# A change to a kernel

A Trainium2 kernel in raw Bass. Each change is traced through the code before it is run; then its result is given, and at the end why.

## The inputs

From the reference program:

~~~python
kernel_name = 'mk_seq_postln_d2_jaxref_r8_9a7290'
~~~

The reference program's inputs, by name, type and shape:

~~~text
L0_attn_hidden_states: float32 [8, 512, 128]
L0_attn_Wq: float32 [128, 1024]
L0_attn_Wk: float32 [128, 1024]
L0_attn_Wv: float32 [128, 1024]
L0_attn_Wo: float32 [1024, 128]
L0_attn_rel_bias_table: float32 [32, 16]
L0_ffn_gate_W: float32 [128, 8]
L0_ffn_gate_b: float32 [8]
L0_ffn_W1: float32 [8, 128, 256]
L0_ffn_b1: float32 [8, 256]
L0_ffn_W2: float32 [8, 256, 128]
L0_ffn_b2: float32 [8, 128]
L0_ffn_ln_gamma: float32 [128]
L0_ffn_ln_beta: float32 [128]
L1_attn_qkv_w: float32 [128, 384]
L1_attn_qkv_b: float32 [384]
L1_attn_qn_scale: float32 [8]
L1_attn_qn_bias: float32 [8]
L1_attn_kn_scale: float32 [8]
L1_attn_kn_bias: float32 [8]
L1_attn_ttt_gate: float32 [128, 512]
L1_attn_ttt_val: float32 [128, 512]
L1_attn_ttt_proj: float32 [512, 128]
L1_attn_proj_w: float32 [128, 128]
L1_attn_proj_b: float32 [128]
L1_ffn_norm_weight: float32 [128]
L1_ffn_router_weight: float32 [16, 128]
L1_ffn_router_bias: float32 [16]
L1_ffn_fc1_weight: float32 [16, 512, 128]
L1_ffn_fc1_bias: float32 [16, 512]
L1_ffn_fc2_weight: float32 [16, 128, 512]
L1_ffn_fc2_bias: float32 [16, 128]
~~~

## The kernel

This version passes the check below. Parts that the changes do not touch are left out, as marked.

~~~python
from contextlib import ExitStack
import math
import numpy as np
import concourse.bass as bass
from concourse import mybir
from concourse.alu_op_type import AluOpType as ALU
F32 = mybir.dt.float32
F32R = mybir.dt.float32r
BF16 = mybir.dt.bfloat16
I32 = mybir.dt.int32
U32 = mybir.dt.uint32
ACT = mybir.ActivationFunctionType
AX = mybir.AxisListType
P = 128
D = 128
BATCH, SEQ = 8, 512
N_TOK = BATCH * SEQ
TILES = N_TOK // P
CHUNKS = N_TOK // 512
HEADS, D_KV = 16, 64
# ... lines 21 to 32 left out
class Core:
# ... lines 34 to 37 left out
    def sem(self, name):
        self.n += 1
        self.semaphores.append(self.nc.alloc_semaphore(f"{name}_{self.n}"))
        return self.semaphores[-1]
# ... lines 42 to 45 left out
    def sb(self, stack, name, shape, dt=F32):
        self.n += 1
        return stack.enter_context(self.nc.sbuf_tensor(f"{name}_{self.n}", shape, dt))
    def ps(self, stack, name, shape, dt=F32):
        self.n += 1
        return stack.enter_context(self.nc.psum_tensor(f"{name}_{self.n}", shape, dt))
def prepare(core, ins, keep):
# ... lines 53 to 56 left out
    PAIRS = HEADS // 2
    with ExitStack() as st:
# ... lines 59 to 62 left out
        wT = core.sb(st, "wT", [P, 2, 2, P])
        turned = [core.ps(st, f"turned{i}", [P, 4, P]) for i in range(2)]
        folded = [[core.ps(st, f"folded{i}{a}", [P, 4, P]) for a in range(2)] for i in range(2)]
        x_ps = [core.ps(st, f"xt_ps{i}", [P, 4, P]) for i in range(2)]
# ... lines 67 to 98 left out
        def _(pe):
# ... lines 100 to 105 left out
            def turn(r):
                if r >= 2:
                    pe.wait_ge(turn_copied, r - 1)
                for j, w in enumerate((wq, wk)):
                    mm = pe.transpose(turned[r % 2][:, j, :], w[:, r * P:(r + 1) * P], ident[:, :])
                mm.then_inc(turn_done, 1)
# ... lines 112 to 144 left out
        def _(dve):
            def turn(r):
                dve.wait_ge(turn_done, r + 1)
                if r >= 2:
                    dve.wait_ge(fold_done, r - 1)
                dve.tensor_copy(wT[:, r % 2, :, :], turned[r % 2][:, 0:2, :]).then_inc(turn_copied, 1)
# ... lines 151 to 213 left out
def attention(core, keep):
# ... lines 215 to 217 left out
    QT = SEQ // P
    ITEMS, PAIRS = HEADS * BATCH, HEADS // 2
    GROUP = 4
    GW = GROUP * D_KV
    with ExitStack() as st:
# ... lines 223 to 226 left out
        val = two("val", [P, QT, 2 * GW], F32R)
        ctxT = core.sb(st, "ctxT", [P, SEQ])
        negmax, total, inv = two("negmax", [P, QT]), two("total", [P, QT]), two("inv", [P, QT])
# ... lines 230 to 247 left out
        after = lambda n, k: not isinstance(n, int) or n >= k
# ... lines 249 to 271 left out
        def _(pe):
# ... lines 273 to 286 left out
            def step(n, b, h):
# ... lines 288 to 329 left out
                if turns:
# ... lines 331 to 333 left out
                    first = slot(hb // GROUP).start + hb % GROUP // 2 * P
# ... lines 335 to 347 left out
        def _(act):
# ... lines 349 to 356 left out
            def turn(back, c):
                act.wait_ge(turn_done, QT * back + c + 1)
                if c == 0 and after(back, 1):
                    act.wait_ge(ctx_done, back)
                act.copy(probT[0][:, c, :], turn_ps[c % 2][:, :]).then_inc(turned_hi, 1)
# ... lines 362 to 392 left out
        def _(dve):
# ... lines 394 to 401 left out
            def score(n, p, i, h):
                dve.wait_ge(score_done, QT * n + i + 1)
                dve.memset(carrier[0:1, i:i + 1], 0.0)
                first = i * P
# ... lines 406 to 445 left out
def layernorm(core, src, dst):
    nc = core.nc
    GROUPS, G = 4, TILES // 4
    ORDER = (0, 1, 3, 2)
    with ExitStack() as st:
        sq = [core.sb(st, f"ln_sq{i}", [P, G, D]) for i in range(2)]
        tot, var = core.sb(st, "ln_tot", [P, TILES]), core.sb(st, "ln_var", [P, TILES])
        std, inv = core.sb(st, "ln_std", [P, TILES]), core.sb(st, "ln_inv", [P, TILES])
        summed, meaned, centred, last_centred, squared, var_ready, var_eps, std_ready, inv_ready, scaled = (core.sem("ln_" + n) for n in (
# ... lines 455 to 508 left out
def flat(ap):
    return ap.rearrange("p a b -> p (a b)")
# ... lines 511 to 566 left out
def places_0(core, keep):
    nc = core.nc
    hot, top, source, weight, expert, home = (keep[k] for k in ("hot", "top", "source", "weight", "expert", "home"))
    R, S, K = 2, SLOT_TILES, SLOT_GROUPS
    with ExitStack() as st:
        ones, before = core.sb(st, "ones", [P, P]), core.sb(st, "before", [P, P])
# ... lines 573 to 584 left out
        ones_ready, const_ready, counted, did, tiled, weighed, turned_back = (core.sem(n) for n in (
# ... lines 586 to 589 left out
        def _(pool):
            iota = lambda out, pattern, mult: pool.iota(out, pattern=pattern, base=0, channel_multiplier=mult,
                                                        allow_small_or_imprecise_dtypes=True).then_inc(const_ready, 1)
            pool.memset(ones[:, :], 1.0).then_inc(ones_ready, 1)
            pool.wait_ge(ones_ready, 1)
            pool.affine_select(out=before[:, :], in_=ones[:, :], compare_op=ALU.is_gt, fill=0.0, base=0,
                               pattern=[[1, P]], channel_multiplier=-1).then_inc(const_ready, 1)
            pool.memset(carry_t[:, :, 0:1], 0.0).then_inc(const_ready, 1)
            pool.memset(carry_e[:, :, 0:1], 0.0).then_inc(const_ready, 1)
            pool.memset(carry_e[:, :, 1:], 1.0).then_inc(const_ready, 1)
# ... lines 600 to 607 left out
        def _(pe):
            pe.wait_ge(const_ready, 1)
# ... lines 610 to 622 left out
        def _(dve):
# ... lines 624 to 634 left out
            dve.wait_ge(const_ready, CONSTS)
# ... lines 636 to 672 left out
def experts_0(core, keep, i):
# ... lines 674 to 678 left out
    G, F, RING = PAIR, H_0 // P, 4
    GROUPS = SLOT_GROUPS
    with ExitStack() as st:
# ... lines 682 to 687 left out
        x_ps, h_ps, t_ps, y_ps = bank("x_ps"), bank("h_ps"), bank("t_ps"), bank("y_ps")
        names = ("one_ready", "ids_ready", "x_turned", "x_ready", "rest_ready", "h_done", "hs_ready", "h_turned", "hT_ready", "y_done", "y_ready", "row_ready")
        (one_ready, ids_ready, x_turned, x_ready, rest_ready, h_done, hs_ready, h_turned, hT_ready, y_done, y_ready, row_ready) = (core.sem(n) for n in names)
        gathered, sent = [core.sem(f"gathered{j}") for j in range(RING)], [core.sem(f"sent{j}") for j in range(RING)]
# ... lines 692 to 726 left out
        def _(pe):
            if i == 0:
                pe.wait_ge(keep["w_in"], 96)
            def step(n, p):
                if live(n):
                    pe.wait_ge(gathered[p], 16 * G * visits(n, p))
                    if again(n, 2):
                        pe.wait_ge(x_ready, n - 1)
# ... lines 735 to 738 left out
                if live(m):
                    e = expert_of(pe, m)
                    pe.wait_ge(x_ready, m + 1)
# ... lines 742 to 769 left out
        def _(act):
            def step(n, p):
                if live(n):
# ... lines 773 to 775 left out
                    act.copy(flat(xgT[p % 2][:, :, :]), x_ps[p % 2][:, 0:G * P]).then_inc(x_ready, 1)
                    if again(n, RING):
                        act.wait_ge(row_ready, n - RING + 1)
                    act.copy(rest[p][:, :, :], xg[p][:, :, IN_W - D:]).then_inc(rest_ready, 1)
# ... lines 780 to 828 left out
def finish_0(core, keep, gamma, beta):
    nc = core.nc
    x = keep["x"]
    GROUPS, G = 4, TILES // 4
    with ExitStack() as st:
# ... lines 834 to 836 left out
        mean, var, std, inv = ([core.sb(st, f"{n}{i}", [P, TILES]) for i in range(2)] for n in ("fmean", "fvar", "fstd", "finv"))
        did, finished = core.sem("fdid"), core.sem("finished")
        fetched = [core.sem(f"fetched{g}") for g in range(GROUPS)]
        centred, squared, var_ready, rooted, inv_ready = ([core.sem(f"{n}{i}") for i in range(2)] for n in (
# ... lines 841 to 851 left out
        def _(dve):
# ... lines 853 to 862 left out
            def variance(k, g):
                dve.wait_ge(squared[k], g + 1)
                then(dve.tensor_reduce(var[k][:, tiles[g]], sq[k][:, :, :], AX.X, ALU.add))
                dve.tensor_scalar(var[k][:, tiles[g]], var[k][:, tiles[g]], 1.0 / D, LN_EPS, ALU.mult, ALU.add).then_inc(var_ready[k], 1)
            def invert(k, g):
                dve.wait_ge(rooted[k], g + 1)
                dve.reciprocal(inv[k][:, tiles[g]], std[k][:, tiles[g]]).then_inc(inv_ready[k], 1)
            then(dve.tensor_tensor(plus[:, :, :], x[:, :, :], along(beta, TILES), ALU.add))
            for g in range(GROUPS + 1):
# ... lines 872 to 880 left out
                if g < GROUPS:
                    invert(0, g)
                    dve.wait_ge(inv_ready[0], g + 1)
# ... lines 884 to 888 left out
        def _(act):
            def square(k, g):
# ... lines 891 to 893 left out
                act.activation(sq[k][:, :, :], f[:, tiles[g], :], ACT.Square).then_inc(squared[k], 1)
            def root(k, g):
                act.wait_ge(var_ready[k], g + 1)
                act.activation(std[k][:, tiles[g]], var[k][:, tiles[g]], ACT.Sqrt).then_inc(rooted[k], 1)
            for g in range(GROUPS + 1):
# ... lines 899 to 904 left out
                if g >= 1:
                    act.wait_ge(inv_ready[1], g)
                    for t in range((g - 1) * G, g * G):
                        act.activation(x[:, t, :], f[:, t, :], ACT.Copy, scale=inv[1][:, t:t + 1]).then_inc(finished, 1)
# ... lines 909 to 911 left out
def ffn_0(core, ins, keep):
# ... lines 913 to 917 left out
    with ExitStack() as st:
# ... lines 919 to 925 left out
        keep["w_in"], keep["x_out"] = w_in, x_out = core.sem("w_in"), core.sem("x_out")
        keep["gw"], keep["gb"], keep["g_in"] = gw, gb, g_in = core.sb(st, "gw", [P, E_0]), core.sb(st, "gb", [P, E_0]), core.sem("g_in")
        with ExitStack() as ph:
            block = ph.enter_context(nc.Block())
            @block.sync
            def _(sp):
# ... lines 932 to 936 left out
                sp.dma_start(flat(b1[:, :, :]), ins["L0_ffn_b1"].rearrange("e h -> (e h)").partition_broadcast(P)).then_inc(w_in, 16)
                sp.dma_start(flat(b2[:, :, :]), ins["L0_ffn_b2"].rearrange("e d -> (e d)").partition_broadcast(P)).then_inc(w_in, 16)
# ... lines 939 to 949 left out
TTT_HEADS, HD = 16, 8
HID = 512
HC = HID // P
NS_A, NS_B, NS_C, NS_ITERS = 3.4445, -4.775, 2.0315, 5
LR, TTT_STEPS = 0.1, 2
def qkv(core, ins, keep):
    nc = core.nc
    xT, qk, v = keep["xT"], keep["qk"], keep["v"]
    GROUPS, G = 8, TILES // 8
    with ExitStack() as st:
# ... lines 960 to 962 left out
        norm = core.sb(st, "norm", [P, TILES, 2 * TTT_HEADS])
        inv = core.sb(st, "inv", [P, TILES, 2 * TTT_HEADS])
        qk_ps = [core.ps(st, f"qk_ps{i}", [P, SEQ]) for i in range(6)]
        v_ps = [core.ps(st, f"v_ps{i}", [P, SEQ]) for i in range(2)]
        laid, mm_done, biased, squared, summed, rooted, did_a, did_b = (core.sem(n) for n in (
            "laid", "mm_done", "biased", "squared", "summed", "rooted", "did_a", "did_b"))
        eps_done, inv_ready, v_biased = (core.sem(n) for n in ("eps_done", "inv_ready", "v_biased"))
        v_done, v_copied = core.sem("v_done"), core.sem("v_copied")
        block = st.enter_context(nc.Block())
        group = lambda g: slice(g * G, (g + 1) * G)
        def finish(eng, g, did):
            heads = qk[:, group(g), :].rearrange("p t (h d) -> p (t h) d", d=HD)
            wide = lambda v: v[:, group(g), :].rearrange("p t h -> p (t h)").unsqueeze(2).to_broadcast([P, G * 2 * TTT_HEADS, HD])
            eng.wait_ge(inv_ready, g + 1)
            eng.tensor_tensor(heads, heads, wide(inv), ALU.mult).then_inc(did, 1)
# ... lines 978 to 993 left out
        def _(dve):
            dve.wait_ge(p_in, 96)
            for g in range(GROUPS + 2):
# ... lines 997 to 1001 left out
                if k >= 0:
                    dve.wait_ge(rooted, k + 1)
                    dve.tensor_scalar(norm[:, group(k), :], norm[:, group(k), :], 1e-6, None, ALU.add).then_inc(eps_done, 1)
                    dve.wait_ge(eps_done, k + 1)
                    dve.reciprocal(inv[:, group(k), :], norm[:, group(k), :]).then_inc(inv_ready, 1)
                k = g - 1
                if 0 <= k < GROUPS:
                    dve.wait_ge(squared, k + 1)
                    dve.tensor_reduce(norm[:, group(k), :], sq[k % 2][:, :, :].rearrange("p t (h d) -> p t h d", d=HD),
                                      AX.X, ALU.add).then_inc(summed, 1)
# ... lines 1012 to 1016 left out
        def _(act):
            for g in range(GROUPS + 1):
                if g < GROUPS:
# ... lines 1020 to 1022 left out
                    act.activation(sq[g % 2][:, :, :], qk[:, group(g), :], ACT.Square).then_inc(squared, 1)
                if g < GROUPS:
                    act.wait_ge(v_done, g + 1)
                    act.copy(flat(v[:, group(g), :]), v_ps[g % 2][:, :]).then_inc(v_copied, 1)
                if g >= 1:
                    act.wait_ge(summed, g)
                    act.activation(norm[:, group(g - 1), :], norm[:, group(g - 1), :], ACT.Sqrt).then_inc(rooted, 1)
# ... lines 1030 to 1044 left out
def ttt_grads(core, keep, grad_ps):
# ... lines 1046 to 1050 left out
    with ExitStack() as st:
        sb = lambda name, shape: [core.sb(st, f"{name}{i}", shape) for i in range(2)]
# ... lines 1053 to 1058 left out
        u_ps, v_ps, hT_ps, dh_ps = (core.ps(st, n, [P, HID]) for n in ("u_ps", "v_ps", "hT_ps", "dh_ps"))
        pred_ps = core.ps(st, "pred_ps", [P, 2, D])
# ... lines 1061 to 1063 left out
        (kT_staged, k_staged, u_done, v_done, sg_ready, v_copied, s_ready, h_ready, c_ready, slope_ready, w_ready,
         h_turned, hT_ready, pred_done, dp_ready, dp_turned, dpT_ready, dh_done, du_ready, dv_ready,
         dwp_done, dwg_done, dwv_done, dpT_hi, w_hi, w_lo) = (core.sem(n) for n in names)
        block = st.enter_context(nc.Block())
        run = lambda eng, step: steps(eng, step, TILES, 3, RING, RING)
        live = lambda n: not isinstance(n, int) or 0 <= n < TILES
        again = lambda n, k=2: not isinstance(n, int) or n >= k
# ... lines 1071 to 1091 left out
        trained = list(zip((keep["gate"], keep["val"], keep["projT"]), (wg, wv, wpT)))
        @block.tensor
        def _(pe):
            pe.wait_ge(w_lo, len(trained))
            def three_passes(to, left, right):
                for k, (i, j) in enumerate(PASSES):
                    mm = pe.matmul(to, left[i][:, :], right[j][:, :], start=(k == 0), stop=(k == 2))
                return mm
            def step(n, r):
# ... lines 1101 to 1112 left out
                if live(m):
# ... lines 1114 to 1116 left out
                    for c in range(HC):
                        mm = pe.transpose(hT_ps[:, c * P:(c + 1) * P], h[(r - 1) % RING][:, c * P:(c + 1) * P], ident[:, :])
                    mm.then_inc(h_turned, 1)
                if live(l):
# ... lines 1121 to 1124 left out
                    for c in range(HC):
                        mm = pe.matmul(dwp_ps[:, c, :], h[(r - 2) % RING][:, c * P:(c + 1) * P], dp[p][:, :], start=isinstance(l, int) and l == 0 and c == 0,
                                       stop=isinstance(l, int) and l == TILES - 1, skip_group_check=True)
                    mm.then_inc(dwp_done, 1)
                if live(m):
# ... lines 1130 to 1132 left out
                    for c in range(HC):
                        mm = pe.matmul(pred_ps[:, 0, :], hT[q][:, c, :], wp[:, c, :], start=(c == 0), stop=(c == HC - 1))
                    mm.then_inc(pred_done, 1)
                if live(o):
                    pe.wait_ge(k_staged, o + 1)
                    pe.wait_ge(du_ready, o + 1)
                    pe.matmul(dwg_ps[:, :], ks[q][:, :], du[q][:, :], start=isinstance(o, int) and o == 0,
                              stop=isinstance(o, int) and o == TILES - 1, skip_group_check=True).then_inc(dwg_done, 1)
                    pe.wait_ge(dv_ready, o + 1)
                    pe.matmul(dwv_ps[:, :], ks[q][:, :], dv[q][:, :], start=isinstance(o, int) and o == 0,
                              stop=isinstance(o, int) and o == TILES - 1, skip_group_check=True).then_inc(dwv_done, 1)
            run(pe, step)
        @block.scalar
        def _(act):
            for whole, (hi, _) in trained:
                act.copy(hi[:, :], whole[:, :]).then_inc(w_hi, 1)
            def step(n, r):
                p, q = r % 2, 1 - r % 2
                m, l = n - 1, n - 2
                if live(l):
# ... lines 1153 to 1155 left out
                    act.copy(dpT[p][0][:, :], pred_ps[:, 1, :]).then_inc(dpT_hi, 1)
                if live(n):
# ... lines 1158 to 1164 left out
                    act.copy(vc[p][:, :], v_ps[:, :]).then_inc(v_copied, 1)
                if live(m):
# ... lines 1167 to 1169 left out
                    act.copy(hT[q][:, :, :].rearrange("p a b -> p (a b)"), hT_ps[:, :]).then_inc(hT_ready, 1)
            run(act, step)
        @block.vector
        def _(dve):
            for k, (whole, (hi, lo)) in enumerate(trained):
# ... lines 1175 to 1183 left out
                    dve.tensor_tensor(dpT[p][1][:, :], pred_ps[:, 1, :], dpT[p][0][:, :].bitcast(F32), ALU.subtract).then_inc(dpT_ready, 1)
                if live(n):
                    dve.wait_ge(sg_ready, n + 1)
                    dve.tensor_tensor(s[r][:, :], u_ps[:, :], sg[p][:, :], ALU.mult).then_inc(s_ready, 1)
                    dve.wait_ge(s_ready, n + 1)
                    if again(n):
                        dve.wait_ge(w_ready, n - 1)
                    dve.scalar_tensor_tensor(c1[p][:, :], s[r][:, :], -1.0, sg[p][:, :], ALU.add, ALU.mult).then_inc(c_ready, 1)
                    dve.wait_ge(c_ready, n + 1)
                    dve.tensor_tensor(c1[p][:, :], s[r][:, :], c1[p][:, :], ALU.subtract).then_inc(slope_ready, 1)
                if live(l):
                    dve.wait_ge(dh_done, l + 1)
                    dve.wait_ge(w_ready, l + 1)
                    if again(l):
                        dve.wait_ge(dwv_done, l - 1)
                    dve.tensor_tensor(du[p][:, :], dh_ps[:, :], w[(r - 2) % RING][:, :], ALU.mult).then_inc(du_ready, 1)
                    dve.tensor_tensor(dv[p][:, :], dh_ps[:, :], s[(r - 2) % RING][:, :], ALU.mult).then_inc(dv_ready, 1)
                if live(n):
                    dve.wait_ge(v_copied, n + 1)
                    if again(n, RING):
                        dve.wait_ge(dwp_done, n - RING + 1)
                    dve.tensor_tensor(h[r][:, :], s[r][:, :], vc[p][:, :], ALU.mult).then_inc(h_ready, 1)
                if live(m):
                    dve.wait_ge(pred_done, m + 1)
                    row = v[:, bass.ds(m, 1), :].rearrange("p a d -> p (a d)")
                    dve.tensor_tensor(dp[q][:, :], pred_ps[:, 0, :], row, ALU.subtract).then_inc(dp_ready, 1)
            run(dve, step)
# ... lines 1211 to 1235 stand in the diff
                act.activation(first[m], x_ps[m], ACT.Copy, scale=grad_scale).then_inc(copied, 1)
            for m in range(M):
                act.wait_ge(copied, m + 1)
                if m:
# ... lines 1240 to 1319 stand in the diff
    with ExitStack() as st:
        pw, pb = core.sb(st, "proj_w", [P, D]), core.sb(st, "proj_b", [P, D])
        wpp = core.sb(st, "wpp", [P, HC, D])
        wg, wv = ([core.sb(st, f"o{n}_{half}", [P, HID], F32R) for half in ("hi", "lo")] for n in ("wg", "wv"))
        w_hi, w_lo = core.sem("ow_hi"), core.sem("ow_lo")
        trained = [(keep["gate"], wg), (keep["val"], wv)]
        sg, s = ([core.sb(st, f"{n}{i}", [P, SEQ]) for i in range(2)] for n in ("osg", "os"))
        hT = [core.sb(st, f"ohT{i}", [P, HC, SEQ]) for i in range(2)]
        u_ps = [core.ps(st, f"ou_ps{i}", [P, SEQ]) for i in range(3)]
        v_ps = [core.ps(st, f"ov_ps{i}", [P, SEQ]) for i in range(3)]
        o_ps = [core.ps(st, f"oo_ps{i}", [P, 4, D]) for i in range(2)]
        p_in, fused, fuse_copied, biased, u_done, sg_ready, s_ready, h_ready, o_done, added = (core.sem(n) for n in (
            "p_in", "fused", "fuse_copied", "biased", "u_done", "sg_ready", "s_ready", "h_ready", "o_done", "added"))
        block = st.enter_context(nc.Block())
        @block.sync
        def _(sp):
            sp.dma_start(pw[:, :], ins["L1_attn_proj_w"]).then_inc(p_in, 16)
            sp.dma_start(pb[:, :], ins["L1_attn_proj_b"].partition_broadcast(P)).then_inc(p_in, 16)
        @block.gpsimd
        def _(pool):
            pool.wait_ge(p_in, 32)
            pool.tensor_tensor(x[:, :, :], x[:, :, :], pb[:, :].unsqueeze(1).to_broadcast([P, TILES, D]), ALU.add).then_inc(biased, 1)
        @block.tensor
        def _(pe):
            pe.wait_ge(p_in, 32)
            for c in range(HC):
                mm = pe.matmul(o_ps[0][:, c, :], wpT[:, c * P:(c + 1) * P], pw[:, :], start=True, stop=True)
# ... lines 1347 to 1349 left out
            def hidden(k, c):
                j = HC * k + c
                b = c % 2
                if not isinstance(j, int) or j >= 2:
                    pe.wait_ge(h_ready, j - 1)
                for to, w in ((u_ps, wg), (v_ps, wv)):
                    for s, (i, j) in enumerate(PASSES):
                        mm = pe.matmul(to[b][:, :], w[i][:, c * P:(c + 1) * P], qT[j][:, bass.ds(k * SEQ, SEQ)], start=(s == 0), stop=(s == 2))
                mm.then_inc(u_done, 1)
            def output(k, p):
                pe.wait_ge(h_ready, HC * (k + 1))
                if not isinstance(k, int) or k >= 2:
                    pe.wait_ge(added, k - 1)
                for t in range(4):
                    for c in range(HC):
                        mm = pe.matmul(o_ps[p][:, t, :], hT[p][:, c, t * P:(t + 1) * P], wpp[:, c, :], start=(c == 0), stop=(c == HC - 1))
                mm.then_inc(o_done, 1)
            def step(n, p):
                if not isinstance(n, int) or n < CHUNKS:
                    for c in range(HC):
                        hidden(n, c)
                if not isinstance(n, int) or n >= 1:
# ... lines 1372 to 1374 left out
        def _(act):
            for whole, (hi, _) in trained:
                act.copy(hi[:, :], whole[:, :]).then_inc(w_hi, 1)
            act.wait_ge(fused, 1)
            act.copy(flat(wpp[:, :, :]), flat(o_ps[0][:, :, :])).then_inc(fuse_copied, 1)
            def step(n, p):
                if not isinstance(n, int) or n < CHUNKS:
                    for c in range(HC):
                        j = HC * n + c
                        act.wait_ge(u_done, j + 1)
                        if not isinstance(j, int) or j >= 2:
# ... lines 1386 to 1389 left out
        def _(dve):
            for k, (whole, (hi, lo)) in enumerate(trained):
                dve.wait_ge(w_hi, k + 1)
                dve.tensor_tensor(lo[:, :], whole[:, :], hi[:, :].bitcast(F32), ALU.subtract).then_inc(w_lo, 1)
            def step(n, p):
                if not isinstance(n, int) or n < CHUNKS:
                    for c in range(HC):
                        j = HC * n + c
                        dve.wait_ge(sg_ready, j + 1)
                        if not isinstance(j, int) or j >= 2:
# ... lines 1400 to 1402 left out
                        if c == 0 and (not isinstance(n, int) or n >= 2):
                            dve.wait_ge(o_done, n - 1)
                        dve.tensor_tensor(hT[p][:, c, :], v_ps[c % 2][:, :], s[c % 2][:, :], ALU.mult).then_inc(h_ready, 1)
                if not isinstance(n, int) or n >= 1:
                    k = n - 1
                    if isinstance(k, int) and k == 0:
# ... lines 1409 to 1413 left out
def ttt_layer(core, ins, keep):
    nc = core.nc
    with ExitStack() as st:
        keep["gate"], keep["val"], keep["projT"] = (core.sb(st, n, [P, HID]) for n in ("gate", "valw", "projT"))
        keep["proj"] = core.sb(st, "proj", [P, HC, D])
        keep["qk"], keep["v"] = core.sb(st, "qk", [P, TILES, 2 * D]), core.sb(st, "v", [P, TILES, D])
        keep["ones"] = core.sb(st, "ones", [P, P])
        w_in, ones_ready, proj_turned, proj_copied = (core.sem(n) for n in ("w_in", "ones_ready", "proj_turned", "proj_copied"))
        keep["qkv_w"], keep["qkv_b"] = core.sb(st, "qkv_w", [P, 3 * D]), core.sb(st, "qkv_b", [P, 3 * D])
        keep["small"] = core.sb(st, "small", [P, 4, HD])
        keep["p_in"] = p_in = core.sem("p_in")
        with ExitStack() as ph:
            block = ph.enter_context(nc.Block())
            @block.sync
            def _(sp):
                sp.dma_start(keep["qkv_w"][:, :], ins["L1_attn_qkv_w"]).then_inc(p_in, 16)
                sp.dma_start(keep["qkv_b"][:, :], ins["L1_attn_qkv_b"].partition_broadcast(P)).then_inc(p_in, 16)
                for i, name in enumerate(("qn_scale", "qn_bias", "kn_scale", "kn_bias")):
                    sp.dma_start(keep["small"][:, i, :], ins["L1_attn_" + name].partition_broadcast(P)).then_inc(p_in, 16)
                sp.dma_start(keep["gate"][:, :], ins["L1_attn_ttt_gate"]).then_inc(w_in, 16)
                sp.dma_start(keep["val"][:, :], ins["L1_attn_ttt_val"]).then_inc(w_in, 16)
                sp.dma_start(keep["proj"][:, :, :], ins["L1_attn_ttt_proj"].rearrange("(c p) d -> p c d", p=P)).then_inc(w_in, 16)
        transpose_tokens(core, keep["x"], keep["xT"], keep["ident"])
        qkv(core, ins, keep)
        with ExitStack() as ph:
            bank = core.ps(ph, "bank", [P, HID])
            block = ph.enter_context(nc.Block())
            @block.gpsimd
            def _(pool):
                pool.memset(keep["ones"][:, :], 1.0).then_inc(ones_ready, 1)
            @block.tensor
            def _(pe):
                pe.wait_ge(w_in, 48)
                for c in range(HC):
                    mm = pe.transpose(bank[:, c * P:(c + 1) * P], keep["proj"][:, c, :], keep["ident"][:, :])
                mm.then_inc(proj_turned, 1)
            @block.vector
            def _(dve):
                dve.wait_ge(proj_turned, 1)
                dve.tensor_copy(keep["projT"][:, :], bank[:, :]).then_inc(proj_copied, 1)
        turned = [core.sb(st, f"turned_{half}", [P, N_TOK], F32R) for half in ("hi", "lo")]
        keep["k_parts"] = keep["q_parts"] = turned
        transpose_parts(core, keep["qk"][:, :, D:2 * D], turned, keep["ident"])
        for _ in range(TTT_STEPS):
            with ExitStack() as ph:
                grad_ps = (core.ps(ph, "dwg_ps", [P, HID]), core.ps(ph, "dwv_ps", [P, HID]), core.ps(ph, "dwp_ps", [P, HC, D]))
# ... lines 1460 to 1462 left out
        transpose_parts(core, keep["qk"][:, :, 0:D], turned, keep["ident"])
        ttt_output(core, ins, keep)
E_1, F_1 = 16, 512
FC = F_1 // P
SEG = P // E_1
CAP = N_TOK // E_1
HALVES = CAP // P
# ... lines 1470 to 1472 left out
def route_1(core, ins, keep):
    nc = core.nc
    x, xT, rows, by_expert, ident = (keep[k] for k in ("x", "xT", "rows", "by_expert", "ident"))
    with ExitStack() as st:
        sq = [core.sb(st, f"rsq{i}", [P, TILES // 4, D]) for i in range(2)]
        ms, inv = core.sb(st, "ms", [P, TILES]), core.sb(st, "rinv", [P, TILES])
        nw = core.sb(st, "nw", [P, D])
        xn = core.sb(st, "xn", [P, TILES, D])
        r_in, squared, summed, did, rooted, by_pool = (core.sem(n) for n in ("r_in", "squared", "summed", "did", "rooted", "by_pool"))
        with ExitStack() as ph:
# ... lines 1483 to 1489 left out
            def _(act):
                for g in range(4):
                    if g >= 2:
                        act.wait_ge(summed, g - 1)
                    act.activation(sq[g % 2][:, :, :], x[:, group(g), :], ACT.Square).then_inc(squared, 1)
                act.wait_ge(did, 1)
                act.activation(ms[:, :], ms[:, :], ACT.Sqrt).then_inc(rooted, 1)
            def scale(eng, groups, did, n):
                for g in groups:
                    eng.tensor_tensor(xn[:, group(g), :], x[:, group(g), :], inv[:, group(g)].unsqueeze(2).to_broadcast([P, G, D]), ALU.mult).then_inc(did, 1)
# ... lines 1500 to 1506 left out
            def _(dve):
                for g in range(4):
                    dve.wait_ge(squared, g + 1)
                    dve.tensor_reduce(ms[:, group(g)], sq[g % 2][:, :, :], AX.X, ALU.add).then_inc(summed, 1)
                dve.wait_ge(summed, 4)
                dve.tensor_scalar(ms[:, :], ms[:, :], 1.0 / D, LN_EPS, ALU.mult, ALU.add).then_inc(did, 1)
                dve.wait_ge(rooted, 1)
                dve.reciprocal(inv[:, :], ms[:, :]).then_inc(did, 1)
# ... lines 1515 to 1531 left out
        w_in, turned, copied, logits_done, wide_done, wide_ready, spread, did2, exp_done = (core.sem(n) for n in (
# ... lines 1533 to 1543 left out
        def _(pe):
            pe.wait_ge(w_in, 32)
            pe.transpose(turn_ps[:, :], rw[:, :], ident[0:E_1, 0:E_1]).then_inc(turned, 1)
            pe.wait_ge(copied, 1)
# ... lines 1548 to 1558 left out
        def _(act):
            act.wait_ge(turned, 1)
            act.copy(rwT[:, :], turn_ps[:, :]).then_inc(copied, 1)
# ... lines 1562 to 1581 left out
def choose_1(core, keep):
# ... lines 1583 to 1585 left out
    with ExitStack() as st:
        i32 = lambda name, shape: core.sb(st, name, shape, I32)
        diff, same, before = i32("diff", [P, P]), core.sb(st, "same", [P, P]), core.sb(st, "before", [P, P])
# ... lines 1589 to 1593 left out
        consts, summed, did = (core.sem(n) for n in ("consts", "summed", "did"))
# ... lines 1595 to 1638 left out
        ones = core.sb(st, "ones_row", [P, SEQ])
        totals, room, offset = core.sb(st, "totals", [P, 2]), core.sb(st, "room", [P, 2]), core.sb(st, "offset", [P, 1])
# ... lines 1641 to 1645 left out
        before_ready, sel_did, offs_done, turned, digits_ready = (core.sem(n) for n in ("before_ready", "sel_did", "offs_done", "turned", "digits_ready"))
        ones_ready = core.sem("ones_ready")
        with ExitStack() as ph:
            block = ph.enter_context(nc.Block())
            @block.gpsimd
            def _(pool):
                pool.affine_select(out=before[:, :], in_=same[:, :], compare_op=ALU.is_gt, fill=0.0, base=0,
                                   pattern=[[1, P]], channel_multiplier=-1).then_inc(before_ready, 1)
                pool.memset(ones[:, :], 1.0).then_inc(ones_ready, 1)
            @block.vector
            def _(dve):
# ... lines 1657 to 1682 left out
                for i in range(2):
                    dve.wait_ge(turned, i + 1)
# ... lines 1685 to 1687 left out
            def _(pe):
# ... lines 1689 to 1691 left out
                pe.matmul(sum_ps[:, 2:3], before[:, :], totals[:, 1:2], start=True, stop=True).then_inc(offs_done, 1)
                pe.wait_ge(sel_did, 9)
                pe.matmul(sum_ps[:, 3:4], before[:, :], sel_total[:, :], start=True, stop=True).then_inc(offs_done, 1)
                for i, src in enumerate((hi, lo)):
# ... lines 1696 to 1698 left out
                    mm.then_inc(turned, 1)
        G = 8
# ... lines 1701 to 1710 left out
        tables, h_ready, l_ready, weighed, part_done, slots_done, masks = (core.sem(n) for n in (
# ... lines 1712 to 1772 left out
def experts_1(core, ins, keep):
# ... lines 1774 to 1776 left out
    with ExitStack() as st:
        sb = lambda name, shape, dt=F32: [core.sb(st, f"{name}{i}", shape, dt) for i in range(2)]
# ... lines 1779 to 1786 left out
        gate = sb("gate1", [P, HALVES])
        xeT, hT, y = sb("xeT", [P, CAP]), sb("ehT", [P, FC, CAP]), sb("ey", [P, HALVES, ACC_W])
        w_ps = [core.ps(st, f"w_ps{i}", [P, FC, P]) for i in range(2)]
        x_ps, b_ps = core.ps(st, "x_ps", [P, CAP]), core.ps(st, "b_ps", [P, E_1 * FC])
# ... lines 1791 to 1795 left out
        (zeroed, acc_cleared, rows_out, b_in, b_turned, b_ready, pads, one_ready, w_in0, w_in1, w_turned, w1_ready, w2_ready,
         ids_ready, gate_ready, b1_ready, x_turned, x_ready, h_done, h_ready, y_done, y_ready, g_ready,
         scattered) = (core.sem(n) for n in names)
        w_in, gathered = (w_in0, w_in1), [core.sem(f"gathered{i}") for i in range(RING)]
# ... lines 1800 to 1820 left out
        def _(pool):
# ... lines 1822 to 1829 left out
            pool.wait_ge(b_ready, 1)
            def carry(p, k):
                pool.tensor_tensor(spare[:, p, k:k + 1], one_col[:, :], one_col[:, :], ALU.mult)
            def step(n, r):
# ... lines 1834 to 1847 left out
                if live(m):
# ... lines 1849 to 1854 left out
                    pool.wait_ge(g_ready, m + 1)
# ... lines 1856 to 1862 left out
        def _(pe):
            pe.wait_ge(b_in, 32)
            pe.transpose(b_ps[:, :], b1_rows[:, :], ident[0:E_1 * FC, 0:E_1 * FC]).then_inc(b_turned, 1)
            def step(n, r):
# ... lines 1867 to 1892 left out
                if live(n):
                    pe.wait_ge(gathered[r], 16 * HALVES * visits(n, r, RING))
                    if not isinstance(n, int) or n >= 1:
                        pe.wait_ge(x_ready, n)
# ... lines 1897 to 1899 left out
                    pe.wait_ge(x_ready, n + 1)
# ... lines 1901 to 1909 left out
        def _(act):
            act.wait_ge(b_turned, 1)
            act.copy(b1_all[:, :], b_ps[:, :]).then_inc(b_ready, 1)
            def step(n, r):
                p = r % 2
                if live(n):
# ... lines 1916 to 1918 left out
                    act.copy(flat(w1T[p][:, :, :]), flat(w_ps[0][:, :, :])).then_inc(w1_ready, 1)
# ... lines 1920 to 1929 left out
        def _(dve):
            def step(n, r):
                p, q = r % 2, 1 - r % 2
                m = n - 1
                if live(n):
# ... lines 1935 to 1937 left out
                    dve.tensor_copy(flat(w2T[p][:, :, :]), flat(w_ps[1][:, :, :])).then_inc(w2_ready, 1)
                if live(m):
# ... lines 1940 to 1942 left out
                    dve.tensor_copy(y[q][:, :, D:D + 1], gate[q][:, :].unsqueeze(2)).then_inc(g_ready, 1)
                    dve.wait_ge(y_done, m + 1)
                    dve.tensor_tensor(y[q][:, :, 0:D], y_ps[:, :, :], gate[q][:, :].unsqueeze(2).to_broadcast([P, HALVES, D]), ALU.mult).then_inc(y_ready, 1)
                if live(n):
# ... lines 1947 to 1949 left out
                    dve.tensor_copy(xeT[p][:, :], x_ps[:, :]).then_inc(x_ready, 1)
                    dve.wait_ge(gathered[r], 16 * HALVES * visits(n, r, RING))
                    dve.tensor_copy(gate[p][:, :], xe[r][:, :, bass.ds(D + n, 1)].rearrange("p a b -> p (a b)")).then_inc(gate_ready, 1)
            run(dve, step)
def combine_1(core, keep):
    nc = core.nc
    x, acc_dram = keep["x"], keep["acc_dram"]
    with ExitStack() as st:
        acc = core.sb(st, "acc", [P, TILES, ACC_W])
        idle, inv = core.sb(st, "idle", [P, TILES]), core.sb(st, "cinv", [P, TILES])
        acc_in, did = core.sem("acc_in"), core.sem("cdid")
# ... lines 1961 to 1965 left out
        def _(dve):
# ... lines 1967 to 1972 left out
            dve.reciprocal(inv[:, :], idle[:, :]).then_inc(did, 1)
            dve.wait_ge(did, 3)
            dve.tensor_tensor(acc[:, :, 0:D], acc[:, :, 0:D], inv[:, :].unsqueeze(2).to_broadcast([P, TILES, D]), ALU.mult).then_inc(did, 1)
# ... lines 1976 to 1994 left out
def store_out(core, src, out):
    nc = core.nc
    with ExitStack() as st:
        out_sent = core.sem("out_sent")
# ... lines 1999 to 2003 left out
def build(nc, ins, out, stop="all"):
    core = Core(nc)
    with ExitStack() as st:
        keep = {
            "x": core.sb(st, "x", [P, TILES, D]),
            "ident": core.sb(st, "ident", [P, P]),
            "bias_line": nc.dram_tensor("bias_line", [HEADS, 2 * SEQ], F32, kind="Internal").ap(),
        }
        with ExitStack() as attn:
            part = lambda name, shape: [core.sb(attn, f"{name}_{half}", shape, F32R) for half in ("hi", "lo")]
# ... lines 2014 to 2043 left out
~~~

## The check

Each version is built for the chip and then run in the instruction-level simulator with its race detector on. The run must end, and the outputs must be finite and agree with the reference within bounds. A version can fail by a data race, a semaphore race, a deadlock, NaN or inf, wrong values, a read of memory that it has not written, or a refusal by the build. The simulator fills memory that was never written with NaN and refuses most reads of bytes that still belong to an earlier tile.

## Change 1, to the kernel above

~~~diff
--- before.py
+++ after.py
@@ -1211,25 +1211,36 @@
 def newton_schulz(core, keep, grad_ps):
     nc = core.nc
     ident, ones = keep["ident"], keep["ones"]
-    theta = [(keep["gate"], None), (keep["val"], None), (keep["projT"], keep["proj"])]
+    gate, val, projT, proj = (keep[k] for k in ("gate", "val", "projT", "proj"))
     grad_scale = 2.0 / (N_TOK * D)
     M = 3
-    with ExitStack() as st:
-        X = [core.sb(st, f"X{m}", [P, HID]) for m in range(M)]
+    assert NS_ITERS == 5
+    with ExitStack() as st:
+        Xs = [[core.sb(st, f"X{m}_{r}", [P, HID]) for m in range(M)] for r in range(3)]
+        X = Xs[0]
         XT = [core.sb(st, f"XT{m}", [P, HC, P]) for m in range(M)]
         sq = core.sb(st, "sq", [P, HID])
         part, norm, inv = core.sb(st, "part", [P, M]), core.sb(st, "norm", [P, M]), core.sb(st, "inv", [P, M])
-        A, T, B = (([core.sb(st, f"{n}{m}", [P, P]) for m in range(M)]) for n in "ATB")
+        A, A2, BA, B, B2, T, T2, G = (([core.sb(st, f"{n}{m}", [P, P]) for m in range(M)])
+                                      for n in ("A", "A2", "BA", "B", "B2", "T", "T2", "G"))
         a_ident = core.sb(st, "a_ident", [P, P])
         xT_ps = [core.ps(st, f"xT_ps{m}", [P, HC, P]) for m in range(M)]
+        tot_ps = core.ps(st, "tot_ps", [P, M])
         x_ps = [flat(g[:, :, :]) if len(g.shape) == 3 else g[:, :] for g in grad_ps]
-        copied, squared, totals, rooted, inv_ready, scaled, turned, x_ready, xT_ready = (core.sem(n) for n in (
-            "copied", "squared", "totals", "rooted", "inv_ready", "scaled", "turned", "x_ready", "xT_ready"))
-        a_done, a_copied, b_half, aa_done, b_ready, bx_done, bxT_done, updated, const_ready, eps_done = (core.sem(n) for n in (
-            "a_done", "a_copied", "b_half", "aa_done", "b_ready", "bx_done", "bxT_done", "updated", "const_ready", "eps_done"))
+        s_ps = [x[:, 0:P] for x in x_ps]
+        names = ("copied", "squared", "totals", "rooted", "eps_done", "inv_ready", "turned", "const_ready", "updated",
+                 "a_done", "a_ready", "t_ready", "aa_done", "b_ready", "ba_done", "ba_ready",
+                 "a2_done", "a2_ready", "t2_ready", "aa2_done", "b2_ready", "g_done", "g_ready",
+                 "x_done", "xT_done", "x_ready", "xT_ready")
+        (copied, squared, totals, rooted, eps_done, inv_ready, turned, const_ready, updated,
+         a_done, a_ready, t_ready, aa_done, b_ready, ba_done, ba_ready,
+         a2_done, a2_ready, t2_ready, aa2_done, b2_ready, g_done, g_ready,
+         x_done, xT_done, x_ready, xT_ready) = (core.sem(n) for n in names)
         block = st.enter_context(nc.Block())
         first = [X[0][:, :], X[1][:, :], flat(XT[2][:, :, :])]
         second = [flat(XT[0][:, :, :]), flat(XT[1][:, :, :]), X[2][:, :]]
+        PAIRS = 2
+        nth = lambda r, m: M * r + m + 1
         @block.scalar
         def _(act):
             for m in range(M):
@@ -1240,80 +1251,116 @@
                     act.wait_ge(squared, m)
                 act.activation(sq[:, :], first[m], ACT.Square, accum_out=part[:, m:m + 1]).then_inc(squared, 1)
             act.wait_ge(totals, 1)
-            act.activation(norm[:, :], xT_ps[0][:, 0, 0:M], ACT.Sqrt).then_inc(rooted, 1)
-            def rounds(r):
+            act.activation(norm[:, :], tot_ps[:, :], ACT.Sqrt).then_inc(rooted, 1)
+            for r in range(PAIRS):
                 for m in range(M):
-                    act.wait_ge(a_done, M * r + m + 1)
-                    act.copy(A[m][:, :], xT_ps[m][:, 0, :]).then_inc(a_copied, 1)
+                    act.wait_ge(ba_done, nth(r, m))
+                    act.copy(BA[m][:, :], s_ps[m]).then_inc(ba_ready, 1)
                 for m in range(M):
-                    act.wait_ge(bxT_done, M * r + m + 1)
-                    act.copy(X[m][:, :], x_ps[m]).then_inc(x_ready, 1)
-            with act.Fori(0, NS_ITERS) as r:
-                rounds(r)
+                    act.wait_ge(x_done, nth(r, m))
+                    act.copy(Xs[r + 1][m][:, :], x_ps[m]).then_inc(x_ready, 1)
         @block.vector
         def _(dve):
             dve.tensor_scalar(a_ident[:, :], ident[:, :], NS_A, None, ALU.mult).then_inc(const_ready, 1)
+            for m in range(M):
+                dve.wait_ge(turned, m + 1)
+                dve.tensor_copy(second[m], flat(xT_ps[m][:, :, :])).then_inc(xT_ready, 1)
             dve.wait_ge(rooted, 1)
             dve.tensor_scalar(norm[:, :], norm[:, :], 1e-7, None, ALU.add).then_inc(eps_done, 1)
             dve.wait_ge(eps_done, 1)
             dve.reciprocal(inv[:, :], norm[:, :]).then_inc(inv_ready, 1)
             dve.wait_ge(inv_ready, 1)
-            dve.wait_ge(squared, M)
-            for m in range(M):
-                dve.tensor_scalar(first[m], first[m], inv[:, m:m + 1], None, ALU.mult).then_inc(scaled, 1)
-            for m in range(M):
-                dve.wait_ge(turned, m + 1)
-                dve.tensor_copy(second[m], flat(xT_ps[m][:, :, :])).then_inc(xT_ready, 1)
-            def rounds(r):
+            dve.wait_ge(const_ready, 1)
+            for r in range(PAIRS + 1):
                 for m in range(M):
-                    dve.wait_ge(a_copied, M * r + m + 1)
-                    dve.scalar_tensor_tensor(T[m][:, :], A[m][:, :], NS_B, a_ident[:, :], ALU.mult, ALU.add).then_inc(b_half, 1)
+                    dve.wait_ge(a_done, nth(r, m))
+                    if r == 0:
+                        dve.tensor_scalar(A[m][:, :], s_ps[m], inv[:, m:m + 1], inv[:, m:m + 1], ALU.mult, ALU.mult).then_inc(a_ready, 1)
+                    else:
+                        dve.tensor_copy(A[m][:, :], s_ps[m]).then_inc(a_ready, 1)
                 for m in range(M):
-                    dve.wait_ge(aa_done, M * r + m + 1)
-                    dve.wait_ge(b_half, M * r + m + 1)
-                    dve.scalar_tensor_tensor(B[m][:, :], x_ps[m][:, 0:P], NS_C, T[m][:, :], ALU.mult, ALU.add).then_inc(b_ready, 1)
+                    dve.wait_ge(a_ready, nth(r, m))
+                    dve.scalar_tensor_tensor(T[m][:, :], A[m][:, :], NS_B, a_ident[:, :], ALU.mult, ALU.add).then_inc(t_ready, 1)
                 for m in range(M):
-                    dve.wait_ge(bxT_done, M * r + m + 1)
+                    dve.wait_ge(aa_done, nth(r, m))
+                    dve.wait_ge(t_ready, nth(r, m))
+                    dve.scalar_tensor_tensor(B[m][:, :], s_ps[m], NS_C, T[m][:, :], ALU.mult, ALU.add).then_inc(b_ready, 1)
+                if r == PAIRS:
+                    break
+                for m in range(M):
+                    dve.wait_ge(a2_done, nth(r, m))
+                    dve.tensor_copy(A2[m][:, :], s_ps[m]).then_inc(a2_ready, 1)
+                for m in range(M):
+                    dve.wait_ge(a2_ready, nth(r, m))
+                    dve.scalar_tensor_tensor(T2[m][:, :], A2[m][:, :], NS_B, a_ident[:, :], ALU.mult, ALU.add).then_inc(t2_ready, 1)
+                for m in range(M):
+                    dve.wait_ge(aa2_done, nth(r, m))
+                    dve.wait_ge(t2_ready, nth(r, m))
+                    dve.scalar_tensor_tensor(B2[m][:, :], s_ps[m], NS_C, T2[m][:, :], ALU.mult, ALU.add).then_inc(b2_ready, 1)
+                for m in range(M):
+                    dve.wait_ge(g_done, nth(r, m))
+                    if r == 0:
+                        dve.tensor_scalar(G[m][:, :], s_ps[m], inv[:, m:m + 1], None, ALU.mult).then_inc(g_ready, 1)
+                    else:
+                        dve.tensor_copy(G[m][:, :], s_ps[m]).then_inc(g_ready, 1)
+                for m in range(M):
+                    dve.wait_ge(xT_done, nth(r, m))
                     dve.tensor_copy(flat(XT[m][:, :, :]), flat(xT_ps[m][:, :, :])).then_inc(xT_ready, 1)
-            with dve.Fori(0, NS_ITERS) as r:
-                rounds(r)
-            dve.wait_ge(x_ready, M * NS_ITERS)
-            dve.wait_ge(xT_ready, M * (NS_ITERS + 1))
-            for m, (w, wT) in enumerate(theta):
-                dve.scalar_tensor_tensor(w[:, :], X[m][:, :], -LR, w[:, :], ALU.mult, ALU.add).then_inc(updated, 1)
-                if wT is not None:
-                    dve.scalar_tensor_tensor(flat(wT[:, :, :]), flat(XT[m][:, :, :]), -LR, flat(wT[:, :, :]), ALU.mult, ALU.add).then_inc(updated, 1)
+            for m, w in enumerate((gate, val, projT)):
+                dve.wait_ge(x_done, nth(PAIRS, m))
+                dve.scalar_tensor_tensor(w[:, :], x_ps[m], -LR, w[:, :], ALU.mult, ALU.add).then_inc(updated, 1)
+            dve.wait_ge(xT_done, M * PAIRS + 1)
+            dve.scalar_tensor_tensor(flat(proj[:, :, :]), flat(xT_ps[2][:, :, :]), -LR, flat(proj[:, :, :]), ALU.mult, ALU.add).then_inc(updated, 1)
             dve.wait_ge(updated, M + 1)
         @block.tensor
         def _(pe):
-            pe.wait_ge(squared, M)
-            pe.matmul(xT_ps[0][:, 0, 0:M], ones[:, :], part[:, :], start=True, stop=True).then_inc(totals, 1)
-            for m in range(M):
-                pe.wait_ge(scaled, m + 1)
+            def turn(m):
+                pe.wait_ge(copied, m + 1)
                 for c in range(HC):
                     src = X[m][:, c * P:(c + 1) * P] if m < 2 else XT[m][:, c, :]
                     mm = pe.transpose(xT_ps[m][:, c, :], src, ident[:, :])
                 mm.then_inc(turned, 1)
-            def rounds(r):
+            def form_a(m):
+                for c in range(HC):
+                    mm = pe.matmul(s_ps[m], XT[m][:, c, :], XT[m][:, c, :], start=(c == 0), stop=(c == HC - 1))
+                mm.then_inc(a_done, 1)
+            for m in range(M):
+                turn(m)
+            pe.wait_ge(squared, M)
+            pe.matmul(tot_ps[:, :], ones[:, :], part[:, :], start=True, stop=True).then_inc(totals, 1)
+            for r in range(PAIRS + 1):
                 for m in range(M):
-                    pe.wait_ge(xT_ready, M * r + m + 1)
-                    for c in range(HC):
-                        mm = pe.matmul(xT_ps[m][:, 0, :], XT[m][:, c, :], XT[m][:, c, :], start=(c == 0), stop=(c == HC - 1))
-                    mm.then_inc(a_done, 1)
+                    pe.wait_ge(xT_ready, nth(r, m))
+                    if r:
+                        pe.wait_ge(x_ready, nth(r - 1, m))
+                    form_a(m)
                 for m in range(M):
-                    pe.wait_ge(a_copied, M * r + m + 1)
-                    if not isinstance(r, int) or r >= 1:
-                        pe.wait_ge(x_ready, M * (r - 1) + m + 1)
-                    pe.matmul(x_ps[m][:, 0:P], A[m][:, :], A[m][:, :], start=True, stop=True).then_inc(aa_done, 1)
+                    pe.wait_ge(a_ready, nth(r, m))
+                    pe.matmul(s_ps[m], A[m][:, :], A[m][:, :], start=True, stop=True).then_inc(aa_done, 1)
+                if r < PAIRS:
+                    for m in range(M):
+                        pe.wait_ge(b_ready, nth(r, m))
+                        pe.matmul(s_ps[m], B[m][:, :], A[m][:, :], start=True, stop=True).then_inc(ba_done, 1)
+                    for m in range(M):
+                        pe.wait_ge(ba_ready, nth(r, m))
+                        pe.matmul(s_ps[m], BA[m][:, :], B[m][:, :], start=True, stop=True).then_inc(a2_done, 1)
+                    for m in range(M):
+                        pe.wait_ge(a2_ready, nth(r, m))
+                        pe.matmul(s_ps[m], A2[m][:, :], A2[m][:, :], start=True, stop=True).then_inc(aa2_done, 1)
+                    for m in range(M):
+                        pe.wait_ge(b2_ready, nth(r, m))
+                        pe.matmul(s_ps[m], B2[m][:, :], B[m][:, :], start=True, stop=True).then_inc(g_done, 1)
                 for m in range(M):
-                    pe.wait_ge(b_ready, M * r + m + 1)
-                    pe.matmul(x_ps[m], B[m][:, :], X[m][:, :], start=True, stop=True)
-                    for c in range(HC):
-                        mm = pe.matmul(xT_ps[m][:, c, :], X[m][:, c * P:(c + 1) * P], B[m][:, :], start=True, stop=True)
-                    mm.then_inc(bxT_done, 1)
-            rounds(0)
-            with pe.Fori(1, NS_ITERS) as r:
-                rounds(r)
+                    left = G[m] if r < PAIRS else B[m]
+                    if r < PAIRS:
+                        pe.wait_ge(g_ready, nth(r, m))
+                    else:
+                        pe.wait_ge(b_ready, nth(r, m))
+                    pe.matmul(x_ps[m], left[:, :], Xs[r][m][:, :], start=True, stop=True).then_inc(x_done, 1)
+                    if r < PAIRS or m == 2:
+                        for c in range(HC):
+                            mm = pe.matmul(xT_ps[m][:, c, :], Xs[r][m][:, c * P:(c + 1) * P], left[:, :], start=True, stop=True)
+                        mm.then_inc(xT_done, 1)
 def ttt_output(core, ins, keep):
     nc = core.nc
     x, qT, wpT = (keep[k] for k in ("x", "q_parts", "projT"))
~~~

### Trace

1. Hunk by hunk.
 - Setup: `theta` goes and four names are taken from `keep`. `X` becomes three sets `Xs[0..2]` of three [P,512] buffers. `T`, `A`, `B` become eight families of [P,P]. A new PSUM tensor `tot_ps` appears. `s_ps[m]` aliases columns 0 to 127 of `x_ps[m]`. The semaphores are renamed, with `scaled` removed.
 - Scalar: Sqrt now reads `tot_ps`. The Fori becomes two unrolled pairs that copy `BA` and `Xs[r+1]`.
 - Vector: the in-place scaling of `first` is gone, with `inv` folded into A and G at r=0. Three rounds follow, and the update reads PSUM.
 - Tensor: the transposes wait on `copied`. Each pair runs A, AA, BA, A2, AA2, G and then X and XT. The last round is single.

2. Space. PSUM holds three gradient banks, three of `xT_ps` (4·128·4 = 2048 bytes each) and one for `tot_ps`, so seven of eight. In SBUF, X grows from 6 to 18 KiB and the small matrices from 4.5 to 12 KiB, 19.5 KiB more per partition. The printed large holders of this phase are `x` 16, `qk` 32, `v` 16, `turned` 32 and the weights about 8 KiB, with `xT` probably 16. The Newton phase itself is about 38 KiB. The sum is near 160 KiB against about 208. Some holders are in unseen lines, so the total is not exact.

3. Semaphores: 27 names instead of 19, in a phase run twice. The core has 256, of which some are reserved. How `Core` gives semaphores back is in lines left out. `ttt_grads` already takes 26 in one phase, so a phase of this size is not itself new; the rest cannot be settled from print.

4. Is the algebra the same? One round is B = aI + bA + cA², X' = BX. Matmul gives lhsT.T @ rhs. `B` against `A` gives BA; `BA` against `B` gives (BA)ᵀB = A·B·B, which equals B·A·B because B is a polynomial in A. That is the next round's A. `B2` against `B` gives B2·B = G. Two pairs and one last round make five, matching `assert NS_ITERS == 5`. `Xs[r+1]` = GᵀX, and `xT_ps` = XᵀG is its transpose exactly, rounding aside.

5. Is normalization lost when `scaled` goes? At r=0, s_ps holds raw XXᵀ, and `inv[:, m:m + 1], inv[:, m:m + 1], ALU.mult, ALU.mult` makes it inv²·XXᵀ. The composed G is then multiplied by `inv` once, and raw X gives G·inv·X. That equals the normalized result. From r=1 plain copies are right. A2 at r=0 derives from scaled A and B, so it needs no factor.

6. Start of phase. Scalar writes `first[m]` and raises `copied` to m+1; PE's `turn(m)` waits `pe.wait_ge(copied, m + 1)` before reading. X[0], X[1] and XT[2] are the sources, and `second` fills XT[0], XT[1] and X[2], disjoint from the buffers that Square still reads. The vector engine waits `turned` m+1, copies, and raises `xT_ready` to 1, 2, 3. `form_a(m)` overwrites the gradient bank: is the scalar read of that bank finished? `xT_ready` nth(0,m)=m+1 follows `turned`, which follows `copied`, so yes.

7. Totals and possible deadlock. PE does three turns, waits `squared` 3, then writes `tot_ps`. Scalar waits `totals` 1, then raises `rooted`. The vector engine does its three `xT_ready` copies before waiting `rooted`. None of those needs anything later. `tot_ps` is a bank of its own, and its columns 0 to 2 are all written before Sqrt reads them.

8. Bank s_ps[m] through r=0, m=0. `a_done` 1: vector reads, `a_ready` 1. PE waits `a_ready` 1 and writes AA. `aa_done` 1: vector makes B, `b_ready` 1. PE waits it and writes BA. `ba_done` 1: scalar copies, `ba_ready` 1. PE writes A2; vector copies, `a2_ready` 1; PE writes AA2; vector makes B2, `b2_ready` 1; PE writes G; vector copies, `g_ready` 1; PE writes the full x_ps. Each overwrite waits on the last reader of the bank. Vector and scalar never hold the bank together: during the BA copy the vector engine can touch this m only after `a2_done`.

9. Middle trip, r=1, m=2. `xT_ready` must reach nth(1,2)=6: three from `second` and three from the pair-0 XT copies. `x_ready` must reach nth(0,2)=3, from scalar's copies into Xs[1]. So form_a overwrites the gradient bank only after scalar has read it. At m=2 `a_done` becomes 6. The XT[m] rewrite waits `xT_done`, and the PE reads of XT in form_a came earlier in the same stream; the tensor page states that matmuls start and complete in program order.

10. Buffers reused between rounds. A, B, BA, A2, B2 and G are read by PE. Each rewrite at r=1 waits on a PE increment later in program order than those reads, for example A waits `a_done` 4 after the r=0 G matmul. T and T2 are read only by vector, and between that read and the rewrite stand waits on PE results that needed `b_ready` or `b2_ready`. Xs needs none of this, as each set is written once.

11. Same-engine read-after-write on vector: the Trainium skill's VectorE page warns that a consecutive read can be stale without a semaphore. A to T waits `a_ready`, T to B waits `t_ready`, A2 to T2 waits `a2_ready`, and T2 to B2 waits `t2_ready`. `norm` and `inv` wait `eps_done` and `inv_ready`; `a_ident` waits `const_ready`. That exhausts the pairs.

12. Last round, r=2. PE waits `xT_ready` nth(2,m)=7 to 9 (3+6=9 raised) and `x_ready` 4 to 6 (6 raised). After B, vector breaks. PE waits `b_ready` 7 to 9 and writes x_ps from B and Xs[2], raising `x_done` to 9. Only m=2 raises `xT_done`, from 6 to 7, matching `M * PAIRS + 1`. Scalar has left its loop, so vector alone reads x_ps. `updated` reaches 3+1=4=`M + 1`. Does the xT_ps[2] write collide with an old read? The pair-1 copy was covered by `xT_ready` 9.

13. Operands. Each `scalar_tensor_tensor` takes at most one PSUM tensor, within the single PSUM input the PSUM page allows VectorE. Two pointer scalars share fp32. Matmuls are fp32 with at most 512 columns into one bank. `start=True` on each group clears the bank's bits, and no other group is open in the bank. The in-place weight update overlaps its input exactly with one SBUF stream.

14. Magnitudes. Raw XXᵀ comes from gradients scaled by 2/(N_TOK·D), small but inside the fp32 range; two successive multiplications by `inv` restore order one. The rewritten A2 carries rounding of fp32 size, and A is formed anew from X each pair.

15. Weighing: no ordering or count fault was found. The riskiest new access is the reuse of s_ps by seven producers a pair, and the scalar `BA` read there is closed by `pe.wait_ge(ba_ready, nth(r, m))`. What remains open is semaphore supply and rounding tolerance, neither shown to fail. The forecast is that the version passes.

Verdict before the run: it passes the check (chance of passing: 88 in 100).

### Result

The version passed the check. It also gave the right result on a Trainium2 chip.

## Why change 1 passed

A near version failed with a data race:

~~~text
RaceCondition: Single-core race (core 0)
WRITE(X0_459) without proper synchronization with prior op READ(X0_459) which is PE instruction #7870, but this WRITE is only synchronized with PE instructions through #7869.
Prior Instruction I-10684 :  PE Matmult out=[dt.float32@xT_ps0_494_set:[[512, 128], [1, 128]]] in=[dt.float32@G0_490_set:[[128, 128], [1, 128]], dt.float32@X0_459_set:[[512, 128], [1, 128]]] start_tensor_calc=True stop_tensor_calc=True tile_size=(128, 128) tile_position=(0, 0) 
Current Instruction I-10448 : ACT TensorCopy wait:S[x_done_521]>=1 out=[dt.float32@X0_459_set:[[512, 128], [1, 512]]] in=[dt.float32@dwg_ps_383_set:[[512, 128], [1, 512]]]  update:S[x_ready_523]++1
~~~

From that version to this one:

~~~diff
--- before.py
+++ after.py
@@ -1217,5 +1217,6 @@
     assert NS_ITERS == 5
     with ExitStack() as st:
-        X = [core.sb(st, f"X{m}", [P, HID]) for m in range(M)]
+        Xs = [[core.sb(st, f"X{m}_{r}", [P, HID]) for m in range(M)] for r in range(3)]
+        X = Xs[0]
         XT = [core.sb(st, f"XT{m}", [P, HC, P]) for m in range(M)]
         sq = core.sb(st, "sq", [P, HID])
@@ -1258,5 +1259,5 @@
                 for m in range(M):
                     act.wait_ge(x_done, nth(r, m))
-                    act.copy(X[m][:, :], x_ps[m]).then_inc(x_ready, 1)
+                    act.copy(Xs[r + 1][m][:, :], x_ps[m]).then_inc(x_ready, 1)
         @block.vector
         def _(dve):
@@ -1356,8 +1357,8 @@
                     else:
                         pe.wait_ge(b_ready, nth(r, m))
-                    pe.matmul(x_ps[m], left[:, :], X[m][:, :], start=True, stop=True).then_inc(x_done, 1)
+                    pe.matmul(x_ps[m], left[:, :], Xs[r][m][:, :], start=True, stop=True).then_inc(x_done, 1)
                     if r < PAIRS or m == 2:
                         for c in range(HC):
-                            mm = pe.matmul(xT_ps[m][:, c, :], X[m][:, c * P:(c + 1) * P], left[:, :], start=True, stop=True)
+                            mm = pe.matmul(xT_ps[m][:, c, :], Xs[r][m][:, c * P:(c + 1) * P], left[:, :], start=True, stop=True)
                         mm.then_inc(xT_done, 1)
 def ttt_output(core, ins, keep):
~~~

The place where it could most easily have broken is the scalar copy of the new X. PE raises `x_done` on the matmul into `x_ps[m]`. For m of 0 to 2 in each pair it then issues four matmuls into `xT_ps[m]` that still read the old X as `Xs[r][m][:, c * P:(c + 1) * P]`. Scalar waits only on `x_done`, so nothing holds its copy until those four reads end.

The line that keeps it right is `act.copy(Xs[r + 1][m][:, :], x_ps[m])`: the write lands in another buffer, and each set in `Xs` is written once per call.

The near version wrote back to the single `X[m]`. Its message names exactly that pair. The ACT copy I-10448, with `x_done_521` at 1 or more, writes X0 and is ordered with PE through #7869 only. PE #7870, I-10684, reads X0 with G0 into `xT_ps0`. The adjacent numbers fit the `x_done` matmul followed by the first transposed one.

The deciding rule is in the message: a write must be ordered after the prior read. The code shows that `x_done` precedes that read. The kernel before the change also had one X, but its scalar copy waited on `bxT_done`, raised on the last transposed matmul.

The trace in hindsight. Step 10 decided the point the near version failed on, with "Xs needs none of this, as each set is written once", but in one clause: it did not say that `x_done` is raised before four further reads of X. Step 15 named the reuse of `s_ps` by seven producers a pair as riskiest instead. The recounts hold: 27 semaphores against 19, 26 in `ttt_grads`, seven PSUM banks of eight, 19.5 KiB more SBUF, and last values `x_done` 9, `xT_done` 7, `xT_ready` 9, `updated` 4. Steps 2 and 3 rested partly on left-out lines. The result settles their doubts on space and semaphore supply, and the rounding tolerance, for the check's inputs.

To carry over. When a semaphore moves to an earlier matmul so that a copy can start sooner, list the later matmuls that still read the copy's destination; either the wait covers the last of them or the copy goes to a different buffer.
